# A change to a kernel

A Trainium2 kernel in raw Bass. Each change is traced through the code before it is run; then its result is given, and at the end why.

## The inputs

From the reference program:

~~~python
kernel_name = 'mk_xattn_ffn_d4_seqx_r8_7de162'
~~~

The reference program's inputs, by name, type and shape:

~~~text
x: float32 [16, 64, 256]
ctx_2048: float32 [16, 64, 256]
L0_xattn_w: float32 [256]
L0_xattn_u: float32 [256]
L0_ffn_W_gate: float32 [16, 256]
L0_ffn_W_qkv: float32 [768, 256]
L1_xattn_wq: float32 [256, 256]
L1_xattn_bq: float32 [256]
L1_xattn_wkv: float32 [512, 256]
L1_xattn_bkv: float32 [512]
L1_xattn_wp: float32 [256, 256]
L1_xattn_bp: float32 [256]
L1_ffn_input2: float32 [256, 256]
L1_ffn_scale: float32 []
L1_ffn_scale1: float32 []
L2_ffn_w_gate_up: float32 [2048, 256]
L2_ffn_w_proj: float32 [256, 1024]
L3_ffn_gate_w: float32 [8, 256]
L3_ffn_w1: float32 [8, 896, 256]
L3_ffn_w2: float32 [8, 256, 896]
L3_ffn_w3: float32 [8, 896, 256]
~~~

## The kernel

This version passes the check below. Parts that the changes do not touch are left out, as marked.

~~~python
from contextlib import ExitStack
import concourse.bass as bass
from concourse import mybir
F32 = mybir.dt.float32
BF16 = mybir.dt.bfloat16
I32 = mybir.dt.int32
U32 = mybir.dt.uint32
ALU = mybir.AluOpType
ACT = mybir.ActivationFunctionType
AX = mybir.AxisListType
P = 128
B, T, D = 16, 64, 256
N = B * T
NT = N // P
KC = D // P
H = 16
HD = D // H
# ... lines 18 to 21 left out
DH = 8
UNITS = N // DH
TU = P // DH
RING = 4
BEHIND = 13
F8_MAX = 448.0
F32_EPS = 2.0 ** -23
H6 = 4 * D
GROUP = 64
# ... lines 31 to 37 stand in the diff
    def link(self, ins):
        self.n = self.n + 1
        ins.then_inc(self.sem, 1)
        self.eng.wait_ge(self.sem, self.n)
def program(nc, x, ctx_2048, ctx_channels, L0_xattn_w, L0_xattn_u, L0_ffn_W_gate, L0_ffn_W_qkv, L1_xattn_wq, L1_xattn_bq,
            L1_xattn_wkv, L1_xattn_bkv, L1_xattn_wp, L1_xattn_bp, L1_ffn_input2, L1_ffn_scale, L1_ffn_scale1,
            L2_ffn_w_gate_up, L2_ffn_w_proj, L3_ffn_gate_w, L3_ffn_experts, out):
    with ExitStack() as ctx:
        def sb(name, shape, dt=F32):
            return ctx.enter_context(nc.sbuf_tensor(name, shape, dt))
        def sem(name):
            return ctx.enter_context(nc.semaphore(name))
        class Signals(dict):
            def __init__(self, stage):
                self.stage = stage
            def __missing__(self, name):
                self[name] = sem(self.stage + name)
                return self[name]
        X = sb("X", [P, NT * D])
        XN = sb("XN", [P, NT * D])
# ... lines 58 to 64 left out
        WORDS = 8 * 21 * 256
        region = sb("region", [P, WORDS])
        top = [WORDS]
        def carve(*shape, dt=F32, at=None):
            n = 1
            for s in shape:
                n *= s
            words = n if dt in (F32, I32, U32) else (n + 1) // 2
            if at is None:
                top[0] -= words
                at = top[0]
            assert at >= 0, "the shared region is full"
            ap = region[:, at:at + words]
            if dt != F32:
                ap = ap.bitcast(dt)
            if len(shape) == 2:
                ap = ap.rearrange("p (a b) -> p a b", a=shape[0])
            if len(shape) == 3:
                ap = ap.rearrange("p (a b c) -> p a b c", a=shape[0], b=shape[1])
            if len(shape) == 4:
                ap = ap.rearrange("p (a b c d) -> p a b c d", a=shape[0], b=shape[1], c=shape[2])
            return ap
        bank = [ctx.enter_context(nc.psum_tensor(f"bank{i}", [P, 1024], F32)) for i in range(4)]
        def ps(b, lo=0, hi=512):
            return bank[b // 2][:, 512 * (b % 2) + lo:512 * (b % 2) + hi]
        C = carve(NT * D)
# ... lines 91 to 105 left out
        ld = Signals("loaded_")
        s_ln = sem("norm_chain")
        s_var = sem("variance_ready")
        s_rstd = sem("rstd_ready")
        s_xn = sem("norm_ready")
        s_dve = sem("vector_chain")
        s_act = sem("scalar_chain")
        s_pool = sem("gpsimd_chain")
        x_done = sem("residual_tiles_done")
        s_out = sem("out_stored")
        s_turn, s_turned = sem("turned_in_psum"), sem("turned_ready")
        TURN = {n: 2 * KC * j for j, n in enumerate(("wkv", "att0", "att1", "att1out", "tern", "moe"))}
# ... lines 118 to 125 left out
        top[0] = after_raw
        QT = carve(KC, N)
        KT = carve(KC, N)
        V = carve(NT, D)
        SEL = carve(NT, 2 * HD)
# ... lines 131 to 146 left out
        at = Signals("a_")
        wide = sb("wide", [P, 22 * D])
        top[0] = WORDS - 2 * NT * D
        STACK = TU * D // 2
# ... lines 151 to 158 left out
        f8a, f8b = carve(N), carve(N)
# ... lines 160 to 163 left out
        q1 = XN[:, :].bitcast(BF16)
        nmax = [carve(TU * KC) for j in range(2)]
        nrest = [carve(TU * KC) for j in range(2)]
        nparts = [carve(3, TU * KC, dt=BF16) for j in range(2)]
        nmaxT = [carve(P, dt=BF16) for j in range(2)]
        fill5 = carve(TU * D, dt=BF16, at=STACK * RING)
# ... lines 170 to 176 stand in the diff
        q_dram = nc.dram_tensor("norm_parts", (3, DH, UNITS, D), BF16, kind="Internal").ap()
# ... lines 178 to 194 stand in the diff
        x6rest = carve(KC, N)
        x6 = [carve(KC, N, dt=BF16) for _ in range(3)]
        silu = carve(512)
        H6B = [carve(H6) for _ in range(2)]
        HT6 = [carve(H6) for _ in range(2)]
        h6sq = carve(H6)
# ... lines 201 to 206 stand in the diff
        g7 = Signals("b_")
        gwT = wide[:, 5 * P * KC * 4 - KC * E8:5 * P * KC * 4].rearrange("p (c e) -> p c e", c=KC)
        XT8 = wide[:, 0:KC * N].rearrange("p (c t) -> p c t", c=KC)
        at8 = [KC * N]
        def small(*shape, dt=F32):
            n = 1
            for q in shape:
# ... lines 214 to 222 left out
        before = small(P // 2).bitcast(BF16)
# ... lines 224 to 236 left out
        xbT = [wide[:, 2 * D + D * j:3 * D + D * j] for j in range(2)]
        yb = [wide[:, 4 * D + D * j:5 * D + D * j] for j in range(2)]
        silu8 = wide[:, 6 * D:6 * D + I8]
        HB8 = [wide[:, 6 * D + I8 * (j + 1):6 * D + I8 * (j + 2)] for j in range(2)]
        HT8 = [XN[:, I8 * j:I8 * j + I8] for j in range(2)]
        YG = region[:, 0:2 * NT * D].rearrange("p (k t d) -> p k t d", k=2, t=NT)
        xs_dram = nc.dram_tensor("slot_rows", (SLOTS * P, D), F32, kind="Internal").ap()
# ... lines 244 to 254 stand in the diff
                last = e.bn_aggr(meanvar[:, 2 * i:2 * i + 2], stats[:, 6 * i:6 * i + 6])
            ch.link(last)
            e.tensor_scalar(vareps[:, :], meanvar[:, 1:2 * NT:2], 1e-5, None, ALU.add).then_inc(s_var, 1)
            e.wait_ge(s_rstd, s + 1)
            for i in range(NT):
                e.tensor_scalar(XN[:, D * i:D * i + D], X[:, D * i:D * i + D], meanvar[:, 2 * i:2 * i + 1],
                                rstd[:, i:i + 1], ALU.subtract, ALU.mult).then_inc(s_xn, 1)
        def pool_norm(e, s):
            e.wait_ge(s_var, s + 1)
            e.tensor_tensor(rstd[:, :], vareps[:, :], half_neg[:, :], ALU.pow).then_inc(s_rstd, 1)
# ... lines 265 to 280 left out
        def split3(e, ch, src, rest, parts):
            ch.link(e.tensor_copy(parts[0], src))
            ch.link(e.tensor_tensor(rest, src, parts[0], ALU.subtract))
            ch.link(e.tensor_copy(parts[1], rest))
            ch.link(e.tensor_tensor(rest, rest, parts[1], ALU.subtract))
            return e.tensor_copy(parts[2], rest)
        def w_blocks():
            def flat(dst, raw, rows):
# ... lines 289 to 292 left out
        def pool_attention(e, ch, s):
            a = at
            def kbd(i):
                if i >= 2:
                    e.wait_ge(a["s"], NT * s + i - 1)
                for c in range(1 if s == 0 else KC):
                    src = kTs if s == 0 else KT[:, c, P * i:P * i + P]
# ... lines 300 to 302 left out
            if s == 0:
                for t in range(NT + 1):
# ... lines 305 to 307 left out
                    if t < NT:
# ... lines 309 to 311 left out
                        e.tensor_copy(krep, SEL[:, t, 0:HD].unsqueeze(1).broadcast_to([P, HC, HD])).then_inc(a["krep"], 1)
# ... lines 313 to 316 left out
        def pe_attention(e, s, token_to_channel):
            a = at
            e.wait_ge(s_xn, NT * (s + 2)) if s == 0 else e.wait_ge(a["oq"], NT)
            e.wait_ge(s_wt, 2)
            e.wait_ge(ld["wqkv"], 32)
# ... lines 322 to 329 left out
            e.wait_ge(s_turned, TURN[f"att{s}"] + 4)
            if s == 0:
                project_T(wqkvT, 0, XT, 4, a["qps"])
            else:
                project_T(wqT, 0, XT, 4, a["qps"])
                e.wait_ge(ld["ctxT"], 16)
                e.wait_ge(ld["wkv"], 16)
# ... lines 337 to 365 left out
            def scores(i):
# ... lines 367 to 376 left out
                for c in range(KC):
# ... lines 378 to 380 left out
                    for b in range(2):
                        rows = slice(T * b, T * b + T)
# ... lines 383 to 395 left out
            def values(i):
# ... lines 397 to 429 left out
        def act_attention(e, ch, s, leave, turned):
# ... lines 431 to 446 left out
            def probs(i):
# ... lines 448 to 451 left out
            def value_blocks(i):
# ... lines 453 to 462 left out
                for b in range(2):
                    for h2 in range(2):
                        if s == 0:
                            dst = VBD[i % 2][T * h2:T * h2 + T, b, 0, (HD + 1) * h2:(HD + 1) * h2 + HD]
                            src = SEL[T * b:T * b + T, i, HD:2 * HD]
                        else:
                            dst = VBD[i % 2][T * h2:T * h2 + T, b, :, (HD + 1) * h2:(HD + 1) * h2 + HD]
                            src = V[T * b:T * b + T, i, :].rearrange("p (j h d) -> p j h d", h=2, d=HD)[:, :, h2, :]
# ... lines 471 to 489 left out
        def vec_attention(e, ch, s):
# ... lines 491 to 525 left out
            def shift(i):
# ... lines 527 to 529 left out
                src = bank[0 if s == 0 or i % 2 == 0 else 3][:, :].rearrange("p (h m) -> p h m", m=T)
# ... lines 531 to 540 left out
            def normalise(i):
# ... lines 542 to 549 left out
                if s == 0:
                    xi = X[:, D * i:D * i + D]
                    e.tensor_tensor(xi, xi, dst, ALU.add).then_inc(x_done, 1)
                else:
                    quantise(e, ch, dst, XN[:, D * i:D * i + D], gate[:, 7, 0:4]).then_inc(a["on"], 1)
# ... lines 555 to 561 left out
            if s == 1:
                for i in range(NT):
# ... lines 564 to 570 left out
                    e.tensor_tensor(xi, xi, ps(4 + i // 2, D * (i % 2), D * (i % 2) + D), ALU.add).then_inc(x_done, 1)
        def vec_f8(e, ch):
            e.wait_ge(f["ld"], 48)
            e.wait_ge(x_done, 3 * NT)
# ... lines 575 to 578 left out
            round_f8(e, ch, w, f8b[:, 0:KC * D], q2.rearrange("p a b -> p (a b)")).then_inc(f["q2"], 1)
            e.wait_ge(f["q2"], 1)
            vec_norm(e, ch, 3)
            e.wait_ge(s_xn, 4 * NT)
            for hf in range(2):
                cols = slice(N * hf, N * hf + N)
# ... lines 585 to 588 left out
            for i in range(NT):
                e.wait_ge(f["prj"], i + 2 - i % 2)
                xi = X[:, D * i:D * i + D]
                e.scalar_tensor_tensor(xi, ps(4 + i // 2, D * (i % 2), D * (i % 2) + D), fsc[:, 4:5], xi,
                                       ALU.mult, ALU.add).then_inc(x_done, 1)
        def pe_f8(e):
            e.wait_ge(x_done, 3 * NT)
# ... lines 596 to 610 left out
        def act_f8(e):
            for g in range(2 * KC):
                c, hf = g % KC, g // KC
                e.wait_ge(f["tps"], g + 1)
                e.activation(q1T[:, c, 512 * hf:512 * hf + 512], ps(g).bitcast(BF16)[:, 0:512], ACT.Copy).then_inc(f["q1T"], 1)
        ROWS = 9 * DH
        PAIRS = UNITS // 2
# ... lines 618 to 627 left out
        def sp_first_keys(e):
# ... lines 629 to 632 left out
            for i in range(RING):
                sp_stack_k(e, i)
        def sp_stack_k(e, i):
            if i >= RING:
                e.wait_ge(g5["s2"], TP5 * (i - RING + 1))
            for r in range(3):
                e.dma_start(KS[i % RING][3 * DH * r:3 * DH * (r + 1), :, :],
                            c_dram[r:r + 3, :, TU * i:TU * i + TU, :].rearrange("j k u d -> (j k) u d"))\
                    .then_inc(g5[f"ks{i % RING}"], 16)
        def sp_stack_q(e, i):
            e.wait_ge(g5[f"qst{i % RING}"], 16 * 3 * (i // RING + 1))
            src = q_dram[:, :, TU * i:TU * i + TU, :].rearrange("j k u d -> (j k) (u d)")
            e.dma_start(QS[i % RING][0:ROWS, :, :].rearrange("p u d -> p (u d)"),
                        src.unsqueeze(0).broadcast_to([3, 3 * DH, TU * D])).then_inc(g5[f"qs{i % RING}"], 16)
            e.dma_start(QS[i % RING][ROWS:ROWS + 3, :, :], fill5[0:3, :].rearrange("p (u d) -> p u d", d=D))\
                .then_inc(g5[f"qs{i % RING}"], 16)
        def sp_channel(e):
            def store(i):
                if i < NT:
                    e.wait_ge(g5["qpart"], i + 1)
                    sp_parts(e, i, q_dram, qpart, g5[f"qst{i % RING}"])
            def stack(i):
                if i < NT:
                    if i >= RING:
# ... lines 657 to 680 left out
        def values_in(e, i):
            e.wait_ge(g5[f"ost{i % 2}"], 16 * (i // 2 + 1))
            if i >= 2:
                e.wait_ge(x_done, 4 * NT + i - 1)
            v = o_dram[i].rearrange("q (g r) d -> (q g) r d", g=4)
            for dst, lo in ((NUM5, 0), (DEN5, DH)):
                e.dma_start(dst[i % 2], v[:, lo:lo + DH, :])                    .then_inc(g5[f"oin{i % 2}"], 16)
        def pool_context_parts(e, ch):
            e.wait_ge(ld["ctx"], 16)
            half = N * D // P // 2
            for h_ in range(2):
                cols = slice(half * h_, half * h_ + half)
                ch.link(split3(e, ch, C[:, cols], crest, [c[:, cols] for c in cpart]))
                e.sem_inc(g5["cpart"], 1)
        def pool_blank_keys(e, ch):
            e.wait_ge(g5["cst"], 16 * 5 * NT)
            e.wait_ge(at["kbd"], NT)
# ... lines 698 to 702 left out
        def pool_channel(e, ch):
            e.wait_ge(x_done, 3 * NT)
            e.wait_ge(s_rstd, 4)
# ... lines 706 to 711 left out
        def pair_steps(fns):
            for w in range(PAIRS + max(lag for _, lag in fns) + 1):
                for fn, lag in fns:
                    if 0 <= w - lag < PAIRS:
                        fn(w - lag)
        def pe_channel(e):
            e.wait_ge(x_done, 4 * NT)
            e.wait_ge(g5["kone"], 16 * RING)
            e.wait_ge(g5["vt"], 2)
            def scores(w, u):
                i, n = w // TP5, 2 * w + u
                if w % TP5 == 0 and u == 0:
                    e.wait_ge(g5[f"ks{i % RING}"], 48 * (i // RING + 1))
                    e.wait_ge(g5[f"qs{i % RING}"], 32 * (i // RING + 1))
                if w >= 1:
                    e.wait_ge(g5["max"], n - 1)
                for mc in range(KC):
                    last = e.matmul(ps(u, D * mc, D * mc + D), QS[i % RING][:, n % TU, P * mc:P * mc + P],
                                    KS[i % RING][:, n % TU, :], start=True, stop=True)
                last.then_inc(g5["s"], 1)
            def maxima_T(w):
# ... lines 733 to 752 left out
            def values(w):
# ... lines 754 to 759 left out
                for nc_ in range(KC):
                    for g in range(4):
                        n = 4 * q + g
                        flat = VT1[:, nc_, :, :].rearrange("p u k -> p (u k)")
                        last = e.matmul(ps(6, 0, D)[32 * g:32 * g + 32, :], flat[:, 2 * DH * n:2 * DH * n + 32],
                                        PT5[(2 * q + g // 2) % 4][:, 512 * (g % 2) + D * nc_:512 * (g % 2) + D * nc_ + D],
                                        start=(nc_ == 0), stop=(nc_ == KC - 1))
                last.then_inc(g5["pv"], 1)
# ... lines 768 to 773 stand in the diff
                .then_inc(g5["vt"], 1)
            def probs(w):
                e.wait_ge(g5["s2"], w + 1)
# ... lines 777 to 779 left out
            def maxima_T(w):
# ... lines 781 to 789 left out
                e.dma_start(n_dram[i], nmaxT[i % 2][0:3 * TU * KC, :]).then_inc(g5[f"nst{i % 2}"], 16)
            def values(w):
# ... lines 792 to 795 left out
                if i >= 2:
                    e.wait_ge(g5[f"ost{i % 2}"], 16 * (i // 2))
                e.activation(OALL[i % 2][:, q % 4, :], ps(6, 0, D), ACT.Copy).then_inc(g5["o"], 1)
# ... lines 799 to 814 stand in the diff
            ch.link(e.tensor_tensor(NUM5[i % 2], NUM5[i % 2], DEN5[i % 2], ALU.mult))
            xi = X[:, D * i:D * i + D]
            e.tensor_tensor(xi, xi, NUM5[i % 2], ALU.add).then_inc(x_done, 1)
        def vec_channel(e, ch):
# ... lines 819 to 824 stand in the diff
                    n = 2 * w + u
                    e.wait_ge(g5["s"], n + 1)
                    if n % TU == 0 and i >= 2:
                        e.wait_ge(g5["n3"], i - 1)
                    at_ = KC * (n % TU)
                    e.tensor_reduce(nmax[i % 2][:, at_:at_ + KC], ps(u).rearrange("p (c n) -> p c n", c=KC), AX.X, ALU.max,
                                    negate=True).then_inc(g5["max"], 1)
                if w % TP5 == TP5 - 1:
# ... lines 833 to 835 left out
                    split3(e, ch, nmax[i % 2], nrest[i % 2], [nparts[i % 2][:, j, :] for j in range(3)]).then_inc(g5["n3"], 1)
            def invert(w):
                if w % TP5 == TP5 - 1:
# ... lines 839 to 874 stand in the diff
            for q in range(2):
                g.append((wpjT.rearrange("p a b -> p (a b)")[:, 8 * P * q:8 * P * q + 8 * P],
                          [tp[:, r, P * k:P * k + P] for k in range(4 * q, 4 * q + 4) for r in range(KC)]))
# ... lines 878 to 887 stand in the diff
                    if i >= 2:
                        e.wait_ge(g6["tps"], i - 1)
                        e.wait_ge(g6["sq"], i - 1)
                    e.tensor_tensor(H6B[i % 2][:, 512 * hf:512 * hf + 512], silu, bank[hf][:, 512:1024], ALU.mult)\
                        .then_inc(g6["h"], 1)
            def mean_square(i):
                e.wait_ge(g6["sq"], i + 1)
                e.tensor_scalar(ssq[:, i:i + 1], ssq[:, i:i + 1], 1.0 / H6, F32_EPS, ALU.mult, ALU.add).then_inc(g6["ms"], 1)
# ... lines 896 to 900 left out
            def add(i):
                e.wait_ge(g6["prj"], i + 1)
                e.wait_ge(g6["inv"], i + 1)
                xi = X[:, D * i:D * i + D]
                e.scalar_tensor_tensor(xi, ps(6 + i % 2, 0, D), sinv[:, i:i + 1], xi, ALU.mult, ALU.add).then_inc(x_done, 1)
            tile_steps([(hidden, 0), (mean_square, 1), (hidden_T, 1), (add, 2)])
        def tile_steps(fns):
            for t in range(NT + 2):
# ... lines 909 to 924 stand in the diff
                    if i + hf >= 1:
                        e.wait_ge(g6["h"], 2 * i + hf)
                    e.activation(silu, bank[hf][:, 0:512], ACT.Silu).then_inc(g6["silu"], 1)
# ... lines 928 to 932 left out
            def hidden_T(i):
                e.wait_ge(g6["tps"], i + 1)
                if i >= 2:
                    e.wait_ge(g6["prj"], i - 1)
# ... lines 937 to 955 stand in the diff
                        for c in range(KC):
                            for gu in range(2):
                                lo = H6 * gu + 512 * hf
                                last = e.matmul(bank[hf][:, 512 * gu:512 * gu + 512], x6[j][:, c, P * i:P * i + P],
                                                guT[:, c, lo:lo + 512], start=(j == 0 and c == 0), stop=(j == 2 and c == KC - 1))
# ... lines 961 to 969 left out
            def project(i):
                e.wait_ge(g6["htA"], i + 1)
                e.wait_ge(g6["htD"], i + 1)
                if i >= 2:
                    e.wait_ge(x_done, 5 * NT + i - 1)
                for k in range(H6 // P):
                    last = e.matmul(ps(6 + i % 2, 0, D), HT6[i % 2][:, P * k:P * k + P], wpjT[:, k, :], start=(k == 0),
                                    stop=(k == H6 // P - 1))
# ... lines 978 to 993 stand in the diff
                e.wait_ge(g7["vt"], i + 1)
                if i >= 2:
                    e.wait_ge(x_done, 6 * NT + i - 1)
                for b in range(2):
                    for ec in range(KC):
# ... lines 999 to 1005 stand in the diff
                if i >= 2:
                    e.wait_ge(g7["o"], i - 1)
                    e.wait_ge(g7["vt"], i - 1)
# ... lines 1009 to 1011 left out
                last.then_inc(g7["p"], 1)
        def vec_batch(e, ch):
            vec_norm(e, ch, 6)
            def maxima(i):
                e.wait_ge(g7["s"], i + 1)
                if i >= 2:
                    e.wait_ge(g7["p"], i - 1)
                ch.link(e.tensor_reduce(nmax7[:, i % 2, :], bank[i % 2][:, :].rearrange("p (j d) -> p j d", d=D), AX.X,
                                        ALU.max, negate=True))
                e.tensor_scalar(nmax7[:, i % 2, :], nmax7[:, i % 2, :], D ** -0.5, None, ALU.mult).then_inc(g7["max"], 1)
            def weigh(i):
                e.wait_ge(g7["p"], i + 1)
                if i >= 2:
                    e.wait_ge(g7["o"], i - 1)
                ch.link(e.reciprocal(sum7[:, i % 2, :], sum7[:, i % 2, :]))
                for b in range(2):
                    for ec in range(KC):
                        j = 2 * b + ec
                        last = e.tensor_scalar(VT7[i % 2][:, j, :], CT[:, ec, P * i + T * b:P * i + T * b + T],
                                               sum7[:, i % 2, j:j + 1], None, ALU.mult)
                last.then_inc(g7["vt"], 1)
            def add(i):
# ... lines 1034 to 1041 stand in the diff
            e.wait_ge(x_done, 6 * NT)
            e.dma_start(gwT, L3_ffn_gate_w).then_inc(g8["gld"], 16)
            for x8 in range(E8):
                if x8 == E8 - 2:
                    e.wait_ge(x_done, 7 * NT)
# ... lines 1047 to 1059 left out
        def slot_steps(e, fns):
            most = 4
            first = most + 2 + most % 2
# ... lines 1063 to 1074 left out
        def pool_experts(e, ch):
# ... lines 1076 to 1090 left out
            e.wait_ge(g8["pos"], 1)
            e.wait_ge(g8["zst"], 16)
            for k in range(2):
                for i in range(NT):
                    e.indirect_dma_start(xs_dram, bass.IndirectOffsetOnAxis(ap=pos8[:, k, i:i + 1], axis=0),
                                         XN[:, D * i:D * i + D], None).then_inc(g8["sc"], 16)
# ... lines 1097 to 1102 left out
        def vec_experts(e, ch):
# ... lines 1104 to 1114 left out
            e.tensor_tensor(r["lg"], r["lg"], per_tile(v["mx"]), ALU.subtract).then_inc(g8["lg"], 1)
# ... lines 1116 to 1143 left out
            ch.link(e.tensor_tensor(r["pos"], ps(6, 0, 64).rearrange("p (t e) -> p t e", e=E8),
                                    r["cnt"].rearrange("p e t -> p t e"), ALU.add))
            ch.link(e.tensor_tensor(r["pos"], r["pos"], per_expert(v["base"]), ALU.add))
# ... lines 1147 to 1150 left out
            e.sem_inc(g8["pos"], 1)
# ... lines 1152 to 1156 left out
            def hidden(s, par):
                if later(s, 2):
                    e.wait_ge(g8["tps"], s - 1)
                for hf in range(2):
                    cols = slice(I8 // 2 * hf, I8 // 2 * (hf + 1))
# ... lines 1162 to 1180 left out
        def act_experts(e, turned):
# ... lines 1182 to 1197 left out
            def hidden_T(s, par):
# ... lines 1199 to 1201 left out
                e.activation(HT8[par][:, 0:512], bank[2][:, 0:512], ACT.Copy).then_inc(g8["htA"], 1)
            slot_steps(e, [(rows_T, 0), (hidden_T, 2), (gate_silu, 1)])
        def pe_experts(e, token_to_channel):
            e.wait_ge(s_xn, 8 * NT)
            token_to_channel(XN, 0)
            e.wait_ge(s_turned, TURN["moe"] + 4)
# ... lines 1208 to 1261 left out
        def _(e):
            e.dma_start(X[:, :].rearrange("p (t d) -> p t d", d=D),
                        x.rearrange("(t b) s d -> (b s) t d", b=2)).then_inc(ld["x"], 16)
            for dst, src in ((ucol, L0_xattn_u), (wcol, L0_xattn_w), (bqcol, L1_xattn_bq), (bkcol, L1_xattn_bkv[0:D])):
                e.dma_start(dst, src.rearrange("(c p) -> p c", p=P), allow_slow_non_contiguous=True).then_inc(ld["cols"], 16)
            for dst, src in ((bvrow, L1_xattn_bkv[D:2 * D]), (bprow, L1_xattn_bp)):
                e.dma_start(dst, src.partition_broadcast(P)).then_inc(ld["cols"], 16)
            e.dma_start(wq_raw, L1_xattn_wq.rearrange("(r p) d -> p r d", p=P)).then_inc(ld["wqp"], 16)
            e.dma_start(wp_raw, L1_xattn_wp.rearrange("(r p) d -> p r d", p=P)).then_inc(ld["wqp"], 16)
            e.dma_start(C.rearrange("p (t d) -> p t d", d=D),
                        ctx_2048.rearrange("(t b) s d -> (b s) t d", b=2)).then_inc(ld["ctx"], 16)
            e.dma_start(CT, ctx_channels).then_inc(ld["ctxT"], 16)
            e.dma_start(wqkvT, L0_ffn_W_qkv).then_inc(ld["wqkv"], 16)
            e.dma_start(wgT, L0_ffn_W_gate).then_inc(ld["wqkv"], 16)
            e.dma_start(wkvT, L1_xattn_wkv).then_inc(ld["wkv"], 16)
# ... lines 1277 to 1279 left out
            if STAGES > 3:
                e.wait_ge(x_done, 3 * NT)
                e.dma_start(q2_raw, L1_ffn_input2.rearrange("(c p) d -> p c d", p=P)).then_inc(f["ld"], 16)
                e.dma_start(fsc[:, 0:1], L1_ffn_scale.unsqueeze(0).partition_broadcast(P)).then_inc(f["ld"], 16)
# ... lines 1284 to 1291 stand in the diff
            e.dma_start(out.rearrange("(t b) s d -> (b s) t d", b=2),
                        X[:, :].rearrange("p (t d) -> p t d", d=D)).then_inc(s_out, 16)
            e.wait_ge(s_out, 16)
        @block.gpsimd
        def _(e):
# ... lines 1297 to 1302 left out
            e.wait_ge(ld["cols"], 96)
            ch.link(e.tensor_scalar(nucol, ucol, -1.0, None, ALU.mult))
            ch.link(e.tensor_scalar(nwcol, wcol, -1.0, None, ALU.mult))
            for c in range(KC):
                ch.link(e.tensor_copy(DEC[c][:, 0:N], wcol[:, c:c + 1].broadcast_to([P, N])))
                e.memset(DEC[c][:, 0:N:T], NEG).then_inc(s_dec, 1)
# ... lines 1309 to 1311 left out
            e.wait_ge(ld["ctxT"], 16)
# ... lines 1313 to 1318 left out
            e.wait_ge(x_done, 1 * NT)
# ... lines 1320 to 1333 left out
            for v in VBD:
                for h2 in range(2):
                    e.memset(v[T * h2:T * h2 + T, :, :, (HD + 1) * h2 + HD:(HD + 1) * h2 + HD + 1], 1.0)\
                        .then_inc(at["consts"], 1)
            e.wait_ge(at["consts"], 4)
            for s in (0, 1):
# ... lines 1340 to 1342 left out
                if STAGES > 4 and s == 0:
                    pool_blank_keys(e, ch)
            if STAGES > 3:
                pool_norm(e, 3)
            if STAGES > 4:
                pool_channel(e, ch)
# ... lines 1349 to 1355 stand in the diff
                pool_experts(e, ch)
# ... lines 1357 to 1365 stand in the diff
                                           ident[:, :])
                    last.then_inc(s_turn, 1)
            e.wait_ge(s_xn, NT)
            token_to_channel(XN, 4)
# ... lines 1370 to 1379 left out
            for c in range(KC):
                e.wait_ge(s_yt, c + 1)
                if c == 0:
                    e.wait_ge(s_turned, TURN["wkv"] + 4)
# ... lines 1384 to 1402 left out
        def _(e):
            ch = Chain(e, s_act)
            def turned(dst, first, what):
                leave(dst, first, s_turn, s_turned, base=TURN[what])
            def leave(dst, first, full, done, bias=None, base=0):
                for g in range(2 * KC):
# ... lines 1409 to 1411 left out
                    if bias is None:
                        e.activation(d, ps(first + g), ACT.Copy).then_inc(done, 1)
                    else:
                        e.activation(d, ps(first + g), ACT.Identity, bias=bias[:, c:c + 1]).then_inc(done, 1)
# ... lines 1416 to 1425 left out
            for g, (dst, srcs) in enumerate(w_blocks()):
                e.wait_ge(s_wps, g + 1)
                n = dst.shape[1]
                e.activation(dst, ps(g % 4, 0, n), ACT.Copy).then_inc(s_wt, 1)
# ... lines 1430 to 1521 left out
~~~

## The check

Each version is built for the chip and then run in the instruction-level simulator with its race detector on. The run must end, and the outputs must be finite and agree with the reference within bounds. A version can fail by a data race, a semaphore race, a deadlock, NaN or inf, wrong values, a read of memory that it has not written, or a refusal by the build. The simulator fills memory that was never written with NaN and refuses most reads of bytes that still belong to an earlier tile.

## Change 1, to the kernel above

~~~diff
--- before.py
+++ after.py
@@ -31,7 +31,7 @@
 E8, I8 = 8, 896
 ESIZE = 3 * I8 * D // P
 SLOTS = (2 * N + E8 * (P - 1)) // P
-STAGES = 8
+STAGES = 7
 class Chain:
     def __init__(self, eng, sem):
         self.eng, self.sem, self.n = eng, sem, 0
@@ -170,7 +170,7 @@
         OALL = [wide[:, N * (2 + j):N * (3 + j)].rearrange("p (q d) -> p q d", d=D) for j in range(2)]
         NUM5 = [wide[:, 4 * N + D * j:4 * N + D * j + D] for j in range(2)]
         DEN5 = [wide[:, 4 * N + 2 * D + D * j:4 * N + 3 * D + D * j] for j in range(2)]
-        assert top[0] >= STACK * (RING + 1)
+        low5 = top[0]
         n_dram = nc.dram_tensor("channel_maxima", (NT, 3 * TU * KC, P), BF16, kind="Internal").ap()
         o_dram = nc.dram_tensor("channel_values", (NT, 4, P, D), F32, kind="Internal").ap()
         c_dram = nc.dram_tensor("ctx_parts", (5, DH, UNITS, D), BF16, kind="Internal").ap()
@@ -178,17 +178,23 @@
         f = Signals("f_")
         g5 = Signals("c_")
         top[0] = WORDS - 2 * NT * D
-        tg_raw = carve(2 * H6 // P, D)
-        tp_raw = carve(KC, H6)
-        tg = carve(2 * H6 // P, D, dt=BF16)
-        tp = carve(KC, H6, dt=BF16)
-        tg_flat = tg_raw.rearrange("p a b -> p (a b)")
         TW = 2 * H6 // P * D + KC * H6
         TG = TW // GROUP
-        tscale, tlow, thigh = carve(TG), carve(TG), carve(TG)
-        tscb = carve(TG, dt=BF16)
-        tpos = carve(TW, dt=BF16)
-        tneg = carve(TW, dt=BF16)
+        TCH = 1024
+        t_at = [STACK * (RING + 1)]
+        def beside(n, dt=F32):
+            words = n if dt == F32 else n // 2
+            t_at[0] += words
+            assert t_at[0] <= low5
+            return carve(n, dt=dt, at=t_at[0] - words)
+        tern = beside(TW, BF16)
+        tscale, tlow, thigh = beside(TG), beside(TG), beside(TG)
+        tscb = beside(TG, BF16)
+        tg = tern[:, 0:2 * H6 // P * D].rearrange("p (a b) -> p a b", b=D)
+        tp = tern[:, 2 * H6 // P * D:TW].rearrange("p (a b) -> p a b", b=H6)
+        traw = [wide[:, TCH * j:TCH * j + TCH] for j in range(2)]
+        tpos = [f8a[:, TCH // 2 * j:TCH // 2 * (j + 1)].bitcast(BF16) for j in range(2)]
+        tneg = [f8b[:, TCH // 2 * j:TCH // 2 * (j + 1)].bitcast(BF16) for j in range(2)]
         guT = carve(KC, 2 * H6, dt=BF16)
         wpjT = carve(H6 // P, D)
         XT6 = carve(KC, N)
@@ -201,6 +207,7 @@
         ssq, sinv = carve(NT), carve(NT)
         g6 = Signals("t_")
         top[0] = WORDS - 2 * NT * D
+        C1 = carve(NT * D)
         PR7 = [carve(4, D) for _ in range(2)]
         VT7 = [carve(4, T) for _ in range(2)]
         nmax7, sum7 = carve(2, 4), carve(2, 4)
@@ -244,11 +251,13 @@
         ys_dram = nc.dram_tensor("slot_results", (SLOTS * P, D), F32, kind="Internal").ap()
         g8 = Signals("m_")
         def vec_norm(e, ch, s):
-            if s:
+            if s and s != 5:
                 e.wait_ge(x_done, NT * s)
-            else:
+            if not s:
                 e.wait_ge(ld["x"], 16)
             for i in range(NT):
+                if s == 5:
+                    e.wait_ge(x_done, NT * (s - 1) + i + 1)
                 last = e.bn_stats(stats[:, 6 * i:6 * i + 6], X[:, D * i:D * i + D])
             ch.link(last)
             for i in range(NT):
@@ -768,6 +777,12 @@
             pair_steps([(lambda w: scores(w, 0), 0), (scores_T, BEHIND), (lambda w: scores(w, 1), 0), (maxima_T, 1),
                         (values, BEHIND + 1)])
         def act_channel(e):
+            if STAGES > 5:
+                for c in range(2):
+                    act_ternary_load(e, c)
+                for c in range(2):
+                    act_ternary_cast(e, c)
+                    act_ternary_load(e, c + 2)
             e.wait_ge(ld["ctxT"], 16)
             e.wait_ge(x_done, 3 * NT)
             e.activation(VT1[:, :, 0:UNITS, 0:DH], CT.rearrange("p c (u k) -> p c u k", k=DH), ACT.Copy)\
@@ -799,16 +814,26 @@
             def values_out(w):
                 if w % TP5 == TP5 - 1:
                     act_values_out(e, w // TP5)
-            pair_steps([(maxima_T, 2), (probs, BEHIND), (values, BEHIND + 2), (values_out, BEHIND + 2)])
+            def weights(w):
+                if w in CASTS:
+                    c = CASTS[w]
+                    act_ternary_cast(e, c)
+                    if c + 2 < TW // TCH:
+                        act_ternary_load(e, c + 2)
+            CASTS = {8: 2, 16: 3, 24: 4, 32: 5} if STAGES > 5 else {}
+            pair_steps([(weights, 0), (maxima_T, 2), (probs, BEHIND), (values, BEHIND + 2), (values_out, BEHIND + 2)])
         def split_q(e, ch, i, rest):
             e.wait_ge(s_xn, 4 * NT + i + 1)
             cols = slice(D * i, D * i + D)
             split3(e, ch, XN[:, cols], rest, [q[:, cols] for q in qpart]).then_inc(g5["qpart"], 1)
+        POOL_ORDER = tuple(range(6))
         def pool_channel_tiles(e, ch):
             for i in range(3, NT):
                 e.wait_ge(g5["qpart"], i)
                 split_q(e, ch, i, qrest[1])
             for i in range(NT):
+                if STAGES > 5 and i < TW // TCH:
+                    pool_ternary_weights(e, ch, POOL_ORDER[i])
                 add_values(e, ch, i)
         def add_values(e, ch, i):
             e.wait_ge(g5["inv"], i + 1)
@@ -819,6 +844,9 @@
             vec_norm(e, ch, 4)
             for i in range(3):
                 split_q(e, ch, i, qrest[0])
+            EARLY, LATE = ({20: 2, 44: 3}, {39: 4, 43: 5}) if STAGES > 5 else ({}, {})
+            for c in range(2 if STAGES > 5 else 0):
+                vec_ternary_weights(e, ch, c)
             def maxima(w):
                 i = w // TP5
                 for u in range(2):
@@ -839,36 +867,58 @@
                     i = w // TP5
                     e.wait_ge(g5[f"oin{i % 2}"], 32 * (i // 2 + 1))
                     e.reciprocal(DEN5[i % 2], DEN5[i % 2]).then_inc(g5["inv"], 1)
-            pair_steps([(maxima, 0), (invert, BEHIND + 14)])
+            def weights_early(w):
+                if w in EARLY:
+                    vec_ternary_weights(e, ch, EARLY[w])
+            def weights_late(w):
+                if w in LATE:
+                    vec_ternary_weights(e, ch, LATE[w])
+            pair_steps([(weights_early, 0), (maxima, 0), (invert, BEHIND + 14), (weights_late, BEHIND + 14)])
         def later(w, n):
             return not isinstance(w, int) or w >= n
-        def sp_ternary(e):
-            e.wait_ge(x_done, 5 * NT)
-            e.dma_start(tg_raw, L2_ffn_w_gate_up.rearrange("(r p) d -> p r d", p=P)).then_inc(g6["ld"], 16)
-            e.dma_start(tp_raw, L2_ffn_w_proj.rearrange("(r p) d -> p r d", p=P)).then_inc(g6["ld"], 16)
-        def vec_ternary_weights(e, ch):
-            e.wait_ge(g6["ld"], 32)
-            both = ((tg_raw.rearrange("p a b -> p (a b)"), tg.rearrange("p a b -> p (a b)"), 0),
-                    (tp_raw.rearrange("p a b -> p (a b)"), tp.rearrange("p a b -> p (a b)"), 2 * H6 // P * D))
-            for raw, w, lo in both:
-                n = raw.shape[1]
-                g = slice(lo // GROUP, (lo + n) // GROUP)
-                def by_group(ap):
-                    return ap.rearrange("p (g k) -> p g k", k=GROUP)
-                def spread(ap):
-                    return ap[:, g].unsqueeze(2).broadcast_to([P, n // GROUP, GROUP])
-                pos, neg = tpos[:, lo:lo + n], tneg[:, lo:lo + n]
-                ch.link(e.tensor_copy(w, raw))
-                ch.link(e.tensor_reduce(tscale[:, g], by_group(w), AX.X, ALU.add, apply_absolute_value=True))
-                ch.link(e.tensor_scalar(tscb[:, g], tscale[:, g], 1.0 / GROUP, 1e-8, ALU.mult, ALU.max))
-                e.tensor_scalar(thigh[:, g], tscb[:, g], 0.5 + 2.0 ** -9, None, ALU.mult)
-                ch.link(e.tensor_scalar(tlow[:, g], tscb[:, g], -(0.5 + 2.0 ** -9), None, ALU.mult))
-                e.tensor_tensor(by_group(pos), by_group(w), spread(thigh), ALU.is_gt)
-                ch.link(e.tensor_tensor(by_group(neg), by_group(w), spread(tlow), ALU.is_lt))
-                ch.link(e.tensor_tensor(pos, pos, neg, ALU.subtract))
-                ch.link(e.tensor_tensor(by_group(pos), by_group(pos), spread(tscb), ALU.mult))
-                ch.link(e.tensor_tensor(pos, pos, w, ALU.subtract))
-                e.tensor_tensor(w, w, pos, ALU.add).then_inc(g6["tern"], 1)
+        def ternary_slices(c):
+            return slice(TCH * c, TCH * c + TCH), slice(TCH // GROUP * c, TCH // GROUP * (c + 1))
+        def by_group(ap):
+            return ap.rearrange("p (g k) -> p g k", k=GROUP)
+        def spread(ap):
+            return ap.unsqueeze(2).broadcast_to([P, TCH // GROUP, GROUP])
+        def act_ternary_load(e, c):
+            if c >= 2:
+                e.wait_ge(g6["cast"], c - 1)
+            rows = TCH // D
+            if c < 4:
+                e.dma_start(traw[c % 2].rearrange("p (r d) -> p r d", d=D),
+                            L2_ffn_w_gate_up[P * rows * c:P * rows * (c + 1), :].rearrange("(r p) d -> p r d", p=P))\
+                    .then_inc(g6[f"ld{c % 2}"], 16)
+            else:
+                e.dma_start(traw[c % 2], L2_ffn_w_proj[P * (c - 4):P * (c - 3), :]).then_inc(g6[f"ld{c % 2}"], 16)
+        def act_ternary_cast(e, c):
+            e.wait_ge(g6[f"ld{c % 2}"], 16 * (c // 2 + 1))
+            if c == 0:
+                e.wait_ge(x_done, 3 * NT)
+            e.activation(tern[:, ternary_slices(c)[0]], traw[c % 2], ACT.Copy).then_inc(g6["cast"], 1)
+        def vec_ternary_weights(e, ch, c):
+            cols, g = ternary_slices(c)
+            w = tern[:, cols]
+            e.wait_ge(g6["cast"], c + 1)
+            if c == 0:
+                e.wait_ge(x_done, 4 * NT)
+            if c >= 2:
+                e.wait_ge(g6["tern"], c - 1)
+            ch.link(e.tensor_reduce(tscale[:, g], by_group(w), AX.X, ALU.add, apply_absolute_value=True))
+            ch.link(e.tensor_scalar(tscb[:, g], tscale[:, g], 1.0 / GROUP, 1e-8, ALU.mult, ALU.max))
+            e.tensor_scalar(thigh[:, g], tscb[:, g], 0.5 + 2.0 ** -9, None, ALU.mult)
+            ch.link(e.tensor_scalar(tlow[:, g], tscb[:, g], -(0.5 + 2.0 ** -9), None, ALU.mult))
+            e.tensor_tensor(by_group(tpos[c % 2]), by_group(w), spread(thigh[:, g]), ALU.is_gt)
+            e.tensor_tensor(by_group(tneg[c % 2]), by_group(w), spread(tlow[:, g]), ALU.is_lt).then_inc(g6["sign"], 1)
+        def pool_ternary_weights(e, ch, c):
+            cols, g = ternary_slices(c)
+            w, pos, neg = tern[:, cols], tpos[c % 2], tneg[c % 2]
+            e.wait_ge(g6["sign"], c + 1)
+            ch.link(e.tensor_tensor(pos, pos, neg, ALU.subtract))
+            ch.link(e.tensor_tensor(by_group(pos), by_group(pos), spread(tscb[:, g]), ALU.mult))
+            ch.link(e.tensor_tensor(pos, pos, w, ALU.subtract))
+            e.tensor_tensor(w, w, pos, ALU.add).then_inc(g6["tern"], 1)
         def t6_blocks():
             g = [(guT[:, c, 8 * P * q:8 * P * q + 8 * P], [tg[:, 8 * q + r, P * c:P * c + P] for r in range(8)])
                  for c in range(KC) for q in range(2)]
@@ -878,10 +928,10 @@
             return g
         def vec_ternary(e, ch):
             vec_norm(e, ch, 5)
-            vec_ternary_weights(e, ch)
-            flat = [a.rearrange("p a b -> p (a b)") for a in x6]
-            e.wait_ge(s_turned, TURN["tern"] + 4)
-            split3(e, ch, XT6.rearrange("p a b -> p (a b)"), x6rest.rearrange("p a b -> p (a b)"), flat).then_inc(g6["x3"], 1)
+            for hf in range(2):
+                e.wait_ge(s_turned, TURN["tern"] + 2 * hf + 2)
+                cols = slice(512 * hf, 512 * hf + 512)
+                split3(e, ch, XT6[:, :, cols], x6rest[:, :, cols], [a[:, :, cols] for a in x6]).then_inc(g6["x3"], 1)
             def hidden(i):
                 for hf in range(2):
                     e.wait_ge(g6["silu"], 2 * i + hf + 1)
@@ -909,16 +959,24 @@
                 for fn, lag in fns:
                     if 0 <= t - lag < NT:
                         fn(t - lag)
-        def pool_ternary(e):
+        def pool_masks(e, ch):
+            e.wait_ge(s_rstd, 6)
+            ch.link(e.memset(C1[0:T, :], 0.0))
+            ch.link(e.tensor_copy(C1[T:P, :], C[T:P, :]))
+            e.memset(C[T:P, :], 0.0).then_inc(g7["mask"], 1)
+            e.wait_ge(g7["mask"], 1)
+        def pool_ternary(e, ch):
             pool_norm(e, 5)
+            if STAGES > 6:
+                pool_masks(e, ch)
             for i in range(NT):
                 e.wait_ge(g6["ms"], i + 1)
                 e.tensor_tensor(sinv[:, i:i + 1], ssq[:, i:i + 1], half_neg[:, 0:1], ALU.pow).then_inc(g6["inv"], 1)
         def act_ternary(e, ch, turned):
-            turned(XT6, 0, "tern")
             for g, (dst, _) in enumerate(t6_blocks()):
                 e.wait_ge(g6["wps"], g + 1)
                 e.activation(dst, ps(g % 4 + 4).bitcast(BF16), ACT.Copy).then_inc(g6["w"], 1)
+            turned(XT6, 0, "tern")
             def gate_silu(i):
                 for hf in range(2):
                     e.wait_ge(g6["gu"], 2 * i + hf + 1)
@@ -937,19 +995,22 @@
                 e.activation(HT6[i % 2][:, 0:512], bank[2][:, 0:512], ACT.Copy).then_inc(g6["htA"], 1)
             tile_steps([(gate_silu, 0), (square, 0), (hidden_T, 1)])
         def pe_ternary(e, token_to_channel):
-            e.wait_ge(s_xn, 6 * NT)
-            token_to_channel(XN, 0)
+            e.wait_ge(g5["p"], PAIRS)
+            e.wait_ge(g5["o"], 4 * NT)
             for g, (_, blocks) in enumerate(t6_blocks()):
-                e.wait_ge(g6["tern"], 1 if g < 4 else 2)
+                e.wait_ge(g6["tern"], TW // TCH)
                 if g >= 4:
                     e.wait_ge(g6["w"], g - 3)
                 for j, b in enumerate(blocks):
                     last = e.transpose(ps(g % 4 + 4).bitcast(BF16)[:, P * j:P * j + P], b, identb[:, :])
                 last.then_inc(g6["wps"], 1)
+            token_to_channel(XN, 0, 5)
             e.wait_ge(g6["w"], 6)
-            e.wait_ge(g6["x3"], 1)
             def gate_up(i):
+                e.wait_ge(g6["x3"], 1 + i // 4)
                 for hf in range(2):
+                    if i == 0:
+                        e.wait_ge(s_turned, TURN["tern"] + 4)
                     if i >= 1:
                         e.wait_ge(g6["h"], 2 * i + hf - 1)
                     for j in range(3):
@@ -978,16 +1039,15 @@
                 last.then_inc(g6["prj"], 1)
             tile_steps([(gate_up, 0), (hidden_T, 1), (project, 2)])
         def pe_batch(e):
-            e.wait_ge(ld["ctx"], 16)
+            e.wait_ge(g7["mask"], 1)
             e.wait_ge(s_xn, 7 * NT)
             def scores(i):
                 if i >= 2:
                     e.wait_ge(g7["p"], i - 1)
                 for b in range(2):
-                    rows = slice(T * b, T * b + T)
                     for ec in range(KC):
                         last = e.matmul(bank[i % 2][:, 512 * b + D * ec:512 * b + D * ec + D],
-                                        C[rows, D * i + P * ec:D * i + P * ec + P], XN[rows, D * i:D * i + D],
+                                        (C, C1)[b][:, D * i + P * ec:D * i + P * ec + P], XN[:, D * i:D * i + D],
                                         start=True, stop=True)
                 last.then_inc(g7["s"], 1)
             def values(i):
@@ -999,7 +1059,7 @@
                         last = e.matmul(ps(4 + i % 2, 0, D)[T * b:T * b + T, :], VT7[i % 2][:, 2 * b + ec, :],
                                         PR7[i % 2][:, 2 * b + ec, :], start=(ec == 0), stop=(ec == KC - 1))
                 last.then_inc(g7["o"], 1)
-            tile_steps([(scores, 0), (values, 1)])
+            tile_steps([(scores, 0), (values, 2)])
         def act_batch(e):
             for i in range(NT):
                 e.wait_ge(g7["max"], i + 1)
@@ -1034,8 +1094,8 @@
                 e.wait_ge(g7["o"], i + 1)
                 xi = X[:, D * i:D * i + D]
                 e.tensor_tensor(xi, xi, ps(4 + i % 2, 0, D), ALU.add).then_inc(x_done, 1)
-            for t in range(NT + 2):
-                for fn, lag in ((maxima, 0), (weigh, 1), (add, 2)):
+            for t in range(NT + 3):
+                for fn, lag in ((weigh, 1), (maxima, 0), (add, 3)):
                     if 0 <= t - lag < NT:
                         fn(t - lag)
         def sp_experts(e):
@@ -1284,8 +1344,6 @@
                 e.dma_start(fsc[:, 1:2], L1_ffn_scale1.unsqueeze(0).partition_broadcast(P)).then_inc(f["ld"], 16)
             if STAGES > 4:
                 sp_channel(e)
-            if STAGES > 5:
-                sp_ternary(e)
             if STAGES > 7:
                 sp_experts(e)
             e.wait_ge(x_done, NT * (STAGES - 1 + 1))
@@ -1349,7 +1407,7 @@
                 pool_norm(e, 4)
                 pool_channel_tiles(e, ch)
             if STAGES > 5:
-                pool_ternary(e)
+                pool_ternary(e, ch)
             if STAGES == 7:
                 pool_norm(e, 6)
             if STAGES > 7:
@@ -1357,9 +1415,11 @@
         @block.tensor
         def _(e):
             e.wait_ge(s_ident, 1)
-            def token_to_channel(src, first):
+            def token_to_channel(src, first, stage=None):
                 for g in range(2 * KC):
                     c, hf = g % KC, g // KC
+                    if stage is not None:
+                        e.wait_ge(s_xn, NT * stage + 4 * (hf + 1))
                     for j in range(4):
                         i = 4 * hf + j
                         last = e.transpose(ps(first + g, P * j, P * j + P), src[:, D * i + P * c:D * i + P * c + P],
~~~

### Trace

1. Hunks in order.
   - `STAGES` goes from 8 to 7.
   - An assert becomes `low5 = top[0]`.
   - Ternary buffers: `tern`, `tscale`, `tlow`, `thigh` and `tscb` are placed by `beside` from `STACK * (RING + 1)`. `traw` lies in `wide`, and `tpos`/`tneg` lie in `f8a`/`f8b`. `guT` becomes the first plain `carve` after the top reset.
   - `C1 = carve(NT * D)` becomes the first carve of the batch stage.
   - `vec_norm` waits per tile on `x_done` for s = 5.
   - `act_channel` gains weight loads and casts (`ld0`/`ld1`, `cast`).
   - Pool and Vector take shares of the ternary arithmetic (`sign`, `tern`).
   - `sp_ternary` goes.
   - `vec_ternary` splits `XT6` by half, with `x3` counting 2.
   - `pool_masks` writes `C1` and clears half of `C` (`mask`).
   - `pe_ternary` and `act_ternary` do weight turns before `XT6`; `gate_up` waits change.
   - `pe_batch` uses full-partition operands `(C, C1)[b]`, and its values lag becomes 2. `vec_batch` is reordered, with add lag 3.
   - `token_to_channel` gains `stage`.

2. Constants: N = 1024, NT = 8, KC = 2, H6 = 1024, UNITS = 128, TU = 16, PAIRS = 64, STACK = 2048. TP5 is on an unseen line, but the tile arithmetic fits 8. TW = 16·256 + 2·1024 = 6144 elements, giving six chunks of 1024, and TG = 96.

3. `beside` starts at 2048·5 = 10240 words. `tern` takes 3072, then 3·96 + 48 = 336, ending at 13648. `assert t_at[0] <= low5` guards the upper side. `fill5` sits at 8192 and takes 2048 words, ending at 10240, so it touches but does not overlap. The carves that set `low5` are partly left out; the sum cannot be completed.

4. Do the ternary semaphores deadlock across Vector and Pool? Vector does chunks 0 and 1 first.
   - Chunk 2 at step 20 needs `tern` 1. Pool gives it from `pool_ternary_weights(0)`, before any `add_values`.
   - Chunk 3 at step 44 needs `tern` 2, which follows `add_values(0)`, whose `inv` 1 comes at w = 7 with lag 27, step 34.
   - Chunk 4 at 39 + 27 = 66 needs `tern` 3, after `inv` 2 at step 42.
   - Chunk 5 at step 70 needs `tern` 4, after `inv` 3 at step 50.
   - Pool's `add_values(4)` comes after its wait for `sign` 5, which step 66 supplies. The loads for tile 6 need `add_values(4)`, and Vector reaches tile 6's `invert` at step 82.
   No cycle appears.

5. Casts: `act_ternary_load(e, c + 2)` waits `cast` ≥ c + 1, which is ScalarE's own preceding cast, so `traw[c % 2]` is free. Each load parity has its own semaphore (`ld0`, `ld1`), and the next load of a parity is issued only after the previous was consumed; the counts 16, 32 and 48 are unambiguous. What else uses `wide[:, 0:2048]` at that time is on left-out lines.

6. `tpos`/`tneg` of a parity are rewritten for chunk c ≥ 2 under `e.wait_ge(g6["tern"], c - 1)`, i.e. after Pool finished chunk c − 2. That closes the double buffer. `identb` transposes of `tern` wait for `tern` = TW // TCH = 6, after all six.

7. PSUM in `pe_ternary`: the new waits `g5["p"]` ≥ 64 and `g5["o"]` ≥ 32 hold the weight turns in banks 4..7 until the channel stage's values have left bank 6. `gate_up(0)` adds the `s_turned` wait before writing banks that ScalarE copies `XT6` from. For `hf` = 0 and 1 the output is `bank[hf]`, banks 0 to 3, all four turned by then.

8. Where does `guT` lie? After `top[0] = WORDS - 2 * NT * D`, WORDS = 8·21·256 = 43008, so top = 43008 − 4096 = 38912. The removed `tg_raw`, `tp_raw` and others carved first before; now `beside` passes `at=`, and `carve` lowers `top[0]` only `if at is None`. So `guT = carve(KC, 2 * H6, dt=BF16)` is the first carve to move the top: 2·2048 = 4096 bf16 elements = 2048 words, region 36864..38912.

9. Where does `C1` lie? The next `top[0] = WORDS - 2 * NT * D` resets to 38912 and `C1 = carve(NT * D)` takes 2048 F32 words: region 36864..38912. It is exactly `guT`.

10. Are their lifetimes disjoint? `pool_ternary` runs `pool_norm(e, 5)` and then, as STAGES = 7 > 6, `pool_masks`. That waits only `s_rstd` ≥ 6, which Pool itself has just caused, then does `e.memset(C1[0:T, :], 0.0)` and `e.tensor_copy(C1[T:P, :], C[T:P, :])`. Together they overwrite all 128 partitions of `guT`.

11. Who uses `guT` then? ScalarE writes it in `act_ternary` with `e.activation(dst, ps(g % 4 + 4).bitcast(BF16), ACT.Copy)` for g = 0..3, after `wps`. PE reads `guT[:, c, lo:lo + 512]` in every `gate_up(i)`, i = 0..7. Could a chain put Pool after those reads? Pool's memset depends on `s_var` 6, hence on the statistics of X after `x_done` 5·NT. ScalarE's copies depend on `tern` 6, `p`, `o` and `wps`; no wait in `pool_masks` names `wps`, `w`, `gu` or `h`.

12. Could a chain put the reads after Pool's write as a harmless order? PE reaches `gate_up(0)` after `x3` 1, `s_turned` and `g6["w"]` 6. `x3` follows `XN` tiles, which follow `s_rstd` 6, but that increment is on the `pow` before the memset. `g7["mask"]` is waited for by PE only in `pe_batch`, after all of `gate_up`. So the accesses are unordered in both directions. The Trainium skill says engines run in parallel and are ordered only through semaphores, and calls unsynced concurrent access to one memory a hazard. Even where the memset happened to finish after the ScalarE copies, it would wipe weights `gate_up` needs.

13. `C[T:P, :]` cleared by Pool: its last other reader before `pe_batch` is the `split3` of context on the same engine, whose steps are chained, and other early uses lie stages back. `C` itself sits at 40960..43008, above 38912, with no overlap from the g6 carves.

14. Batch stage order: `weigh(i-1)` precedes `maxima(i)`, and `values` lags 2 with `add` at 3. `maxima(i)` needs `s` i + 1 and `p` i − 1; `scores(i)` needs `p` i − 1. ScalarE supplies `p` from `max`. No cycle shows.

15. STAGES = 7 also skips `sp_experts` and the rest of the mixture stage: the store waits `NT * (STAGES - 1 + 1)` = 56 and writes X without the L3 experts' contribution. That alone would give finite wrong values at the final comparison. It still computes six or seven real stages, so the cut-off is a staging setting, and the diff rewrites real work.

16. Ranking: the `C1`/`guT` overlap is unordered on every schedule and occurs in the ternary stage, before any output comparison. The missing experts would show only at the end. The forecast is a data race between Pool's writes of `C1` and ScalarE's writes or PE's reads of `guT`.

Verdict before the run: it fails with a data race (chance of passing: 2 in 100).

### Result

The version failed with a data race.

~~~text
RaceCondition: Single-core race (core 0)
WRITE(region) without proper synchronization with prior op WRITE(region) which is Activation instruction #296, but this WRITE is only synchronized with Activation instructions through #294.
Prior Instruction I-3813 : ACT Activation wait:S[t_wps]>=1 out=[dt.bfloat16@region_set+73728:[[86016, 128], [1, 1024]]] in=[dt.bfloat16@bank2_set:[[2048, 128], [1, 1024]], 0, 1, 0] func=ActivationFunctionType.Copy  update:S[t_w]++1
Current Instruction I-600 :  PL Memset wait:S[rstd_ready]>=6 out=[dt.float32@region_set+36864:[[43008, 64], [1, 2048]]] mode=Const constant=0  update:S[gpsimd_chain]++1
~~~

## Trying a fix

Steps 8 to 12 found this: Pool's Memset I-600 of `C1` at word 36864 meets ScalarE copy I-3813 into `guT` at bf16 element 73728, the same byte. The masks must follow every `gate_up`. Step 15's cut-off, `STAGES = 7`, also drops the experts and goes back.

~~~diff
--- before.py
+++ after.py
@@ -32,5 +32,5 @@
 ESIZE = 3 * I8 * D // P
 SLOTS = (2 * N + E8 * (P - 1)) // P
-STAGES = 7
+STAGES = 8
 class Chain:
     def __init__(self, eng, sem):
@@ -779,9 +779,7 @@
         def act_channel(e):
             if STAGES > 5:
-                for c in range(2):
-                    act_ternary_load(e, c)
+                act_ternary_load(e, 0)
                 for c in range(2):
                     act_ternary_cast(e, c)
-                    act_ternary_load(e, c + 2)
             e.wait_ge(ld["ctxT"], 16)
             e.wait_ge(x_done, 3 * NT)
@@ -817,8 +815,5 @@
             def weights(w):
                 if w in CASTS:
-                    c = CASTS[w]
-                    act_ternary_cast(e, c)
-                    if c + 2 < TW // TCH:
-                        act_ternary_load(e, c + 2)
+                    act_ternary_cast(e, CASTS[w])
             CASTS = {8: 2, 16: 3, 24: 4, 32: 5} if STAGES > 5 else {}
             pair_steps([(weights, 0), (maxima_T, 2), (probs, BEHIND), (values, BEHIND + 2), (values_out, BEHIND + 2)])
@@ -885,21 +880,23 @@
         def act_ternary_load(e, c):
             if c >= 2:
-                e.wait_ge(g6["cast"], c - 1)
+                e.wait_ge(g6["w"], c - 1)
             rows = TCH // D
             if c < 4:
                 e.dma_start(traw[c % 2].rearrange("p (r d) -> p r d", d=D),
                             L2_ffn_w_gate_up[P * rows * c:P * rows * (c + 1), :].rearrange("(r p) d -> p r d", p=P))\
-                    .then_inc(g6[f"ld{c % 2}"], 16)
+                    .then_inc(g6["ld"], 16)
             else:
-                e.dma_start(traw[c % 2], L2_ffn_w_proj[P * (c - 4):P * (c - 3), :]).then_inc(g6[f"ld{c % 2}"], 16)
+                e.dma_start(traw[c % 2], L2_ffn_w_proj[P * (c - 4):P * (c - 3), :]).then_inc(g6["ld"], 16)
         def act_ternary_cast(e, c):
-            e.wait_ge(g6[f"ld{c % 2}"], 16 * (c // 2 + 1))
+            e.wait_ge(g6["ld"], 16 * (c + 1))
+            if c + 1 < TW // TCH:
+                act_ternary_load(e, c + 1)
             if c == 0:
                 e.wait_ge(x_done, 3 * NT)
-            e.activation(tern[:, ternary_slices(c)[0]], traw[c % 2], ACT.Copy).then_inc(g6["cast"], 1)
+            e.activation(tern[:, ternary_slices(c)[0]], traw[c % 2], ACT.Copy).then_inc(g6["w"], 1)
         def vec_ternary_weights(e, ch, c):
             cols, g = ternary_slices(c)
             w = tern[:, cols]
-            e.wait_ge(g6["cast"], c + 1)
+            e.wait_ge(g6["w"], c + 1)
             if c == 0:
                 e.wait_ge(x_done, 4 * NT)
@@ -911,9 +908,9 @@
             ch.link(e.tensor_scalar(tlow[:, g], tscb[:, g], -(0.5 + 2.0 ** -9), None, ALU.mult))
             e.tensor_tensor(by_group(tpos[c % 2]), by_group(w), spread(thigh[:, g]), ALU.is_gt)
-            e.tensor_tensor(by_group(tneg[c % 2]), by_group(w), spread(tlow[:, g]), ALU.is_lt).then_inc(g6["sign"], 1)
+            e.tensor_tensor(by_group(tneg[c % 2]), by_group(w), spread(tlow[:, g]), ALU.is_lt).then_inc(g6["x3"], 1)
         def pool_ternary_weights(e, ch, c):
             cols, g = ternary_slices(c)
             w, pos, neg = tern[:, cols], tpos[c % 2], tneg[c % 2]
-            e.wait_ge(g6["sign"], c + 1)
+            e.wait_ge(g6["x3"], c + 1)
             ch.link(e.tensor_tensor(pos, pos, neg, ALU.subtract))
             ch.link(e.tensor_tensor(by_group(pos), by_group(pos), spread(tscb[:, g]), ALU.mult))
@@ -964,13 +961,12 @@
             ch.link(e.memset(C1[0:T, :], 0.0))
             ch.link(e.tensor_copy(C1[T:P, :], C[T:P, :]))
-            e.memset(C[T:P, :], 0.0).then_inc(g7["mask"], 1)
-            e.wait_ge(g7["mask"], 1)
+            ch.link(e.memset(C[T:P, :], 0.0))
         def pool_ternary(e, ch):
             pool_norm(e, 5)
-            if STAGES > 6:
-                pool_masks(e, ch)
             for i in range(NT):
                 e.wait_ge(g6["ms"], i + 1)
                 e.tensor_tensor(sinv[:, i:i + 1], ssq[:, i:i + 1], half_neg[:, 0:1], ALU.pow).then_inc(g6["inv"], 1)
+            if STAGES > 6:
+                pool_masks(e, ch)
         def act_ternary(e, ch, turned):
             for g, (dst, _) in enumerate(t6_blocks()):
@@ -1001,12 +997,12 @@
                 e.wait_ge(g6["tern"], TW // TCH)
                 if g >= 4:
-                    e.wait_ge(g6["w"], g - 3)
+                    e.wait_ge(g6["w"], TW // TCH + g - 3)
                 for j, b in enumerate(blocks):
                     last = e.transpose(ps(g % 4 + 4).bitcast(BF16)[:, P * j:P * j + P], b, identb[:, :])
                 last.then_inc(g6["wps"], 1)
             token_to_channel(XN, 0, 5)
-            e.wait_ge(g6["w"], 6)
+            e.wait_ge(g6["w"], TW // TCH + 6)
             def gate_up(i):
-                e.wait_ge(g6["x3"], 1 + i // 4)
+                e.wait_ge(g6["x3"], TW // TCH + 1 + i // 4)
                 for hf in range(2):
                     if i == 0:
@@ -1040,5 +1036,4 @@
             tile_steps([(gate_up, 0), (hidden_T, 1), (project, 2)])
         def pe_batch(e):
-            e.wait_ge(g7["mask"], 1)
             e.wait_ge(s_xn, 7 * NT)
             def scores(i):
~~~

The last `ms` follows `sq` 8, hence every `gu`, so `C1` no longer meets `guT`. Eight stages need room for semaphores: `cast` joins `w`, `sign` joins `x3`, both offset by six; one `ld` serves loads in turn; `mask` gives way to Pool's chain and `s_rstd` 7. That equals the count before the change. Left-out waits on `w` or `x3` and the expert stage are the risks. Chance of passing: 80 in 100.

The patched version passed the check.

The run bears out the reordering: the last `ms` follows all reads of `guT`, so the race is cured, though the two buffers still share words. "The masks must follow every `gate_up`" is too strong: a separate address for `C1` would also do, if the region has room. It gives up clearing beside the ternary stage's turns and matmuls, and two weight loads in flight. The `s_rstd` 7 order and the increments of `sq` and `gu` rest on left-out lines. No message shows that eight stages lack room for the change's own semaphores, so the need to merge them is untested. No hunk was tested alone, nor the version on a chip.

## Why change 1 failed

Two buffers carved from one reset top may share words only if the last use of the one is ordered before the first write of the other, which between two engines takes a wait; the Trainium skill says that engines are ordered only through semaphores. Before the change neither `C1` nor `pool_masks` existed, and the ternary scratch took the top words. A chip would be harmed: one buffer overwrites the other in either order. With `STAGES = 7` the expert result is also never added.

The trace in hindsight. The forecast was right. Steps 8 to 11 decided it. Step 12 goes too far where it calls all the accesses unordered in both directions. On Pool `pool_masks` stands before the `inv` loop, `add(0)` on Vector waits for `inv` 1, `hidden(3)` follows `add(0)` there, and `gate_up(4)` waits for `h` 7 from `hidden(3)`. So the reads from `gate_up(4)` on come after the memset; ScalarE's copies and the reads of `gate_up(0)` to `gate_up(3)` have no such order. The message names ScalarE's write only; those PE reads are likely a second unordered access, not run alone. Steps 3, 5 and 13 rest partly on left-out lines. The second fault of step 15, the skipped experts, was not run by itself; the patched version has `STAGES = 8`.

To carry over. When a change moves scratch out of a region carved from a resettable top, recompute which later carves then start at that top, and check that stages sharing those words are ordered by a wait.
